# A change to a kernel

A Trainium2 kernel in Tile for eight cores. Each change is traced through the code before it is run; then its result is given, and at the end why.

## The inputs

From the reference program:

~~~python
kernel_name = 'mk_prb_d1_jaxref_r4_65530d'
_drawn_inputs = setup_float32
def setup_float32(seed: int=0):
    np.random.seed(seed)
    _w = jnp.asarray
    def _L0_attn_setup():
        import jax, jax.numpy as jnp
        import numpy as np
        B, S, D_MODEL, N_HEADS = (2, 512, 512, 16)
        HEAD_DIM = D_MODEL // N_HEADS
        ROPE_BASE = 10000.0
        def _rope_cos_sin(seq_len, head_dim, dtype):
            inv_freq = 1.0 / ROPE_BASE ** (jnp.arange(0, head_dim, 2, dtype=jnp.float32) / head_dim)
            t = jnp.arange(seq_len, dtype=jnp.float32)
            freqs = jnp.outer(t, inv_freq)
            emb = jnp.concatenate([freqs, freqs], axis=-1)
            return (jnp.cos(emb).astype(dtype), jnp.sin(emb).astype(dtype))
        def _rotate_half(x):
            half = x.shape[-1] // 2
            return jnp.concatenate([-x[..., half:], x[..., :half]], axis=-1)
        def _apply_rope(q, k):
            cos, sin = _rope_cos_sin(q.shape[2], q.shape[3], q.dtype)
            cos = cos[None, None]
            sin = sin[None, None]
            q = q * cos + _rotate_half(q) * sin
            k = k * cos + _rotate_half(k) * sin
            return (q, k)
        key = jax.random.key(0)
        kx, kq, kk, kv, ko = jax.random.split(key, 5)
        s = 1.0 / np.sqrt(D_MODEL)
        return {'x': jax.random.normal(kx, (B, S, D_MODEL), dtype=jnp.float32), 'Wq': jax.random.normal(kq, (D_MODEL, D_MODEL), dtype=jnp.float32) * s, 'Wk': jax.random.normal(kk, (D_MODEL, D_MODEL), dtype=jnp.float32) * s, 'Wv': jax.random.normal(kv, (D_MODEL, D_MODEL), dtype=jnp.float32) * s, 'Wo': jax.random.normal(ko, (D_MODEL, D_MODEL), dtype=jnp.float32) * s}
    _L0_attn_in = _L0_attn_setup()
    def _L0_ffn_setup():
        import jax, jax.numpy as jnp
        import numpy as np
        NUM_EXPERTS_PER_TOK = 2
        key = jax.random.key(0)
        k1, k2, k3, k4 = jax.random.split(key, 4)
        B, S, D, O, E = (4, 512, 512, 512, 8)
        x = jax.random.normal(k1, (B, S, D), dtype=jnp.float32)
        gate_w = jax.random.normal(k2, (E, D), dtype=jnp.float32) * (1.0 / np.sqrt(D))
        expert_w = jax.random.normal(k3, (E, O, D), dtype=jnp.float32) * (1.0 / np.sqrt(D))
        expert_b = jax.random.normal(k4, (E, O), dtype=jnp.float32) * 0.01
        return {'x': x, 'gate_w': gate_w, 'expert_w': expert_w, 'expert_b': expert_b}
    _L0_ffn_in = _L0_ffn_setup()
    _d = {'L0_attn_x': _L0_attn_in['x'], 'L0_attn_Wq': _L0_attn_in['Wq'], 'L0_attn_Wk': _L0_attn_in['Wk'], 'L0_attn_Wv': _L0_attn_in['Wv'], 'L0_attn_Wo': _L0_attn_in['Wo'], 'L0_ffn_gate_w': _L0_ffn_in['gate_w'], 'L0_ffn_expert_w': _L0_ffn_in['expert_w'], 'L0_ffn_expert_b': _L0_ffn_in['expert_b']}
    _x0 = _d['L0_attn_x']
    _d['L0_attn_x'] = jax.random.normal(jax.random.fold_in(jax.random.key(0), 1), (8, 512, 512), dtype=_x0.dtype)
    del _x0
    return _d
def setup_float32(seed=0):
    import zlib
    import numpy as np
    out = dict(_drawn_inputs(seed))
    spreads = {}
    factors = {'L0_ffn_expert_b': 8.0}
    for name, (base, spread) in spreads.items():
        noise = np.random.default_rng([zlib.crc32(name.encode()), seed]).standard_normal(out[name].shape)
        drawn = base * np.exp(spread * noise) if base else spread * noise
        out[name] = jnp.asarray(drawn.astype(out[name].dtype))
    for name, factor in factors.items():
        out[name] = (out[name] * factor).astype(out[name].dtype)
    return out
def setup_inputs():
    return {k: jnp.asarray(v).astype(jnp.bfloat16) for k, v in setup_float32(0).items()}
~~~

## The kernel

This version passes the check below.

~~~python
import numpy as np
from concourse import mybir
from concourse.libnrt import (
    PhysicalAddress,
    get_dma_mask_from_physical,
    logical_to_physical_core_id,
)
DT = mybir.dt
BF = DT.bfloat16
FH = DT.float16
F32 = DT.float32
I32 = DT.int32
U16 = DT.uint16
AF = mybir.ActivationFunctionType
ALU = mybir.AluOpType
ET = mybir.EngineType
AX = mybir.AxisListType
S, D, H, HD, E = 512, 512, 16, 32, 8
NT = S // 128
def input_shard_spec():
    return {"L0_attn_x": (("core_a", "core_b", "hbm"), None, None)}
def _rope_tables():
    import ml_dtypes
    inv = 1.0 / 10000.0 ** (np.arange(0, HD, 2, dtype=np.float32) / HD)
    fr = np.outer(np.arange(S, dtype=np.float32), inv)
    emb = np.concatenate([fr, fr], axis=-1).T
    t = np.concatenate([np.tile(np.cos(emb), (4, 1)), np.tile(np.sin(emb), (4, 1))], axis=1)
    return t.astype(ml_dtypes.bfloat16)
def _mats():
    import ml_dtypes
    perm = np.zeros((128, 128), np.float32)
    for q in range(4):
        for o in range(32):
            if o < 16:
                perm[32 * q + o + 16, 32 * q + o] = -1.0
            else:
                perm[32 * q + o - 16, 32 * q + o] = 1.0
    ident = np.eye(128, dtype=np.float32)
    before = np.triu(np.ones((128, 128), np.float32), 1)
    ones = np.ones((128, 128), np.float32)
    return np.concatenate([ident, perm, before, ones], axis=1).astype(ml_dtypes.bfloat16)
def _consts():
    import ml_dtypes
    sel = np.zeros((128, 8, 128), np.float32)
    for e in range(8):
        sel[e, e, :] = 1.0
    io8 = np.tile(np.arange(8, dtype=np.float32), (128, 1))
    t = np.concatenate([_rope_tables().astype(np.float32), sel.reshape(128, 1024), io8], axis=1)
    return t.astype(ml_dtypes.bfloat16)
def kernel(tc, ins, outs):
    nc = tc.nc
    x_d = ins["L0_attn_x"]
    out = outs[0]
    v, sc, g, pe = nc.vector, nc.scalar, nc.gpsimd, nc.tensor
    d_mats = nc.inline_tensor(_mats())
    d_cst = nc.inline_tensor(_consts())
    scale = 1.0 / float(np.sqrt(np.float32(HD)))
    with (
        tc.sbuf_pool(name="sb", bufs=1) as sb,
        tc.sbuf_pool(name="wk", bufs=3) as wk,
        tc.psum_pool(name="pss", bufs=2) as pss,
        tc.psum_pool(name="psm", bufs=2) as psm,
        tc.psum_pool(name="pso", bufs=2) as pso,
    ):
        every = sb.tile([128, E, NT, D], BF, name="every")
        x = sb.tile([128, NT, D], BF, name="x")
        xr = x_d[0].rearrange("(t p) d -> p t d", p=128)
        mats = sb.tile([128, 512], BF, name="mats")
        cst = sb.tile([128, 2056], BF, name="cst")
        gw = sb.tile([8, D], BF, name="gw")
        eb = sb.tile([8, D], BF, name="eb")
        wT = {}
        xT = sb.tile([128, 4, S], BF, name="xT")
        def load(k, src):
            wT[k] = sb.tile([128, 4, 512], BF, name="w" + str(k))
            nc.sync.dma_start_transpose(out=wT[k][:], in_=src)
        sc.preload_act_table_set("natural_log_exp_and_others")
        nc.sync.dma_start(out=x[:, 0:1], in_=xr[:, 0:1])
        nc.scalar.dma_start(out=x[:, 1:2], in_=xr[:, 1:2])
        nc.sync.dma_start(out=x[:, 2:3], in_=xr[:, 2:3])
        nc.scalar.dma_start(out=x[:, 3:4], in_=xr[:, 3:4])
        nc.scalar.dma_start(out=mats[:], in_=d_mats[:, :])
        load("Wq", ins["L0_attn_Wq"][:, :])
        load("Wk", ins["L0_attn_Wk"][:, :])
        nc.sync.dma_start(out=cst[:], in_=d_cst[:, :])
        nc.sync.dma_start(out=gw[:], in_=ins["L0_ffn_gate_w"][:, :])
        nc.sync.dma_start_transpose(out=xT[:], in_=x_d[0])
        load("Wv", ins["L0_attn_Wv"][:, :])
        nc.sync.dma_start(out=eb[:], in_=ins["L0_ffn_expert_b"][:, :])
        for e in range(E):
            load(e, ins["L0_ffn_expert_w"][e])
            if e == 4:
                load("Wo", ins["L0_attn_Wo"][:, :])
        cos, sin = cst[:, 0:512], cst[:, 512:1024]
        sel = cst[0:8, 1024:2048].rearrange("p (e m) -> p e m", e=8)
        io8 = cst[:, 2048:2056]
        idn, perm, before, ones = (mats[:, 128 * k : 128 * k + 128] for k in range(4))
        warm = sb.tile([128, 512], BF, name="warm")
        v.memset(warm[:].bitcast(F32), 0.0)
        pw = pso.tile([128, S], F32, name="pw", tag="o")
        for k in range(14):
            pe.matmul(pw[:], lhsT=warm[:, 0:128], rhs=warm[:], start=True, stop=True)
        eps = sb.tile([128, 1], F32, name="eps")
        v.memset(eps[:], 1e-5)
        onef = sb.tile([128, 128], F32, name="onef")
        g.memset(onef[:], 1.0)
        xnT = sb.tile([128, 4, S], BF, name="xnT")
        st = sb.tile([128, NT, 6], F32, name="st")
        mv = sb.tile([128, NT, 2], F32, name="mv")
        rs = sb.tile([128, NT], F32, name="rs")
        nm = sb.tile([128, NT], F32, name="nm")
        for t in range(NT):
            v.bn_stats(st[:, t, :], x[:, t, :])
            v.bn_aggr(mv[:, t, :], st[:, t, :])
            sc.activation(rs[:, t : t + 1], mv[:, t, 1:2], AF.Ln, bias=eps[:])
            sc.activation(rs[:, t : t + 1], rs[:, t : t + 1], AF.Exp, scale=-0.5)
            xn = wk.tile([128, D], BF, name="xn")
            v.tensor_scalar(xn[:], x[:, t, :], mv[:, t, 0:1], rs[:, t : t + 1], op0=ALU.subtract, op1=ALU.mult)
            tp = psm.tile([128, 4, 128], BF, name="tp", tag="m")
            for d in range(4):
                pe.transpose(tp[:, d, :], xn[:, d * 128 : d * 128 + 128], idn)
            sc.activation(xnT[:, :, t * 128 : t * 128 + 128], tp[:], AF.Copy)
        v.tensor_scalar(nm[:], mv[:, :, 0], -1.0, None, op0=ALU.mult)
        qk = sb.tile([128, 4, 2, S], BF, name="qk")
        for z, w in enumerate((wT["Wq"], wT["Wk"])):
            for oo in range(2):
                pq = pss.tile([128, 2, S], F32, name="pq", tag="s")
                for b in range(2):
                    for d in range(4):
                        c0 = (2 * oo + b) * 128
                        pe.matmul(pq[:, b, :], lhsT=w[:, d, c0 : c0 + 128], rhs=xnT[:, d, :], start=d == 0, stop=d == 3)
                for b in range(2):
                    qs = wk.tile([128, S], BF, name="qs")
                    sc.activation(qs[:], pq[:, b], AF.Copy)
                    t1 = wk.tile([128, S], BF, name="t1")
                    t2 = wk.tile([128, S], BF, name="t2")
                    v.tensor_tensor(t2[:], qs[:], sin, op=ALU.mult)
                    g.tensor_tensor(t1[:], qs[:], cos, op=ALU.mult)
                    pr = pso.tile([128, S], F32, name="pr", tag="o")
                    pe.matmul(pr[:], lhsT=perm, rhs=t2[:], start=True, stop=True)
                    v.tensor_tensor(qk[:, 2 * oo + b, z], pr[:], t1[:], op=ALU.add)
        gT = sb.tile([128, 4, 8], BF, name="gT")
        tg = psm.tile([128, 4, 8], BF, name="tg", tag="m")
        for d in range(4):
            pe.transpose(tg[:, d, :], gw[:, d * 128 : d * 128 + 128], idn[0:8, 0:8])
        v.tensor_copy(gT[:], tg[:])
        pl = psm.tile([128, NT + 1, E], F32, name="pl", tag="m")
        for d in range(4):
            pe.matmul(pl[:, NT, :], lhsT=ones, rhs=gT[:, d, :], start=d == 0, stop=d == 3)
        for t in range(NT):
            for d in range(4):
                pe.matmul(pl[:, t, :], lhsT=xT[:, d, t * 128 : t * 128 + 128], rhs=gT[:, d, :], start=d == 0, stop=d == 3)
        gs = sb.tile([128, E], F32, name="gs")
        v.tensor_copy(gs[:], pl[:, NT, :])
        L = sb.tile([128, NT, E], F32, name="L")
        top = sb.tile([128, NT, 8], F32, name="top")
        ti = sb.tile([128, NT, 8], U16, name="ti")
        for t in range(NT):
            v.scalar_tensor_tensor(L[:, t, :], gs[:], nm[:, t : t + 1], pl[:, t, :], op0=ALU.mult, op1=ALU.add)
            v.max(top[:, t, :], L[:, t, :])
            v.max_index(ti[:, t, :], top[:, t, :], L[:, t, :])
        shp = [128, NT, E]
        w12 = sb.tile([128, 2, NT], F32, name="w12")
        e2 = sb.tile([128, NT], F32, name="e2")
        v.tensor_tensor(e2[:], top[:, :, 1], top[:, :, 0], op=ALU.subtract)
        v.tensor_tensor(e2[:], e2[:], rs[:], op=ALU.mult)
        sc.activation(e2[:], e2[:], AF.Exp)
        v.tensor_scalar(w12[:, 0], e2[:], 1.0, None, op0=ALU.add)
        v.reciprocal(w12[:, 0], w12[:, 0])
        v.tensor_tensor(w12[:, 1], e2[:], w12[:, 0], op=ALU.mult)
        wg = sb.tile([128, NT, E], BF, name="wg")
        oh = sb.tile([128, 2, NT, E], F32, name="oh")
        for k in range(2):
            v.tensor_tensor(oh[:, k], io8[:, None, :].to_broadcast(shp), ti[:, :, k : k + 1].to_broadcast(shp), op=ALU.is_equal)
            v.tensor_tensor(oh[:, k], oh[:, k], w12[:, k, :, None].to_broadcast(shp), op=ALU.mult)
        v.tensor_tensor(wg[:], oh[:, 0], oh[:, 1], op=ALU.add)
        wgT = sb.tile([8, S], BF, name="wgT")
        tw = psm.tile([8, S], BF, name="tw", tag="m")
        for t in range(NT):
            pe.transpose(tw[:, t * 128 : t * 128 + 128], wg[:, t, :], idn)
        v.tensor_copy(wgT[:], tw[:])
        V = sb.tile([128, NT, H, HD + 1], BF, name="V")
        g.memset(V[:, :, :, HD : HD + 1], 1.0)
        for t in range(NT):
            pv = psm.tile([128, D], F32, name="pv", tag="m")
            for d in range(4):
                pe.matmul(pv[:], lhsT=xnT[:, d, t * 128 : t * 128 + 128], rhs=wT["Wv"][:, d, :], start=d == 0, stop=d == 3)
            sc.activation(V[:, t, :, 0:HD], pv[:].rearrange("p (h d) -> p h d", d=HD), AF.Copy)
        xs = []
        for e in range(E):
            pb = pso.tile([128, S], F32, name="pb", tag="o")
            pe.matmul(pb[:], lhsT=sel[:, e, :], rhs=wgT[:], start=True, stop=True)
            wb = wk.tile([128, S], BF, name="wb")
            sc.activation(wb[:], pb[:], AF.Copy)
            xe = sb.tile([128, 4, S], BF, name="xe%d" % e)
            eng = g if e in (2, 5, 7) else v
            eng.tensor_tensor(xe[:], xnT[:], wb[:, None, :].to_broadcast([128, 4, S]), op=ALU.mult)
            xs.append(xe)
        for t in range(NT):
            g.memset(every[:, :, t].bitcast(F32), 0.0)
        mine = sb.tile([128, NT, D], BF, name="mine")
        sums = sb.tile([128, NT, H], F32, name="sums")
        aTs = sb.tile([128, NT, 4, 128], BF, name="aTs")
        def transposed(i, at):
            tpa = psm.tile([128, 4, 128], BF, name="tpa", tag="m")
            atf = at[:].rearrange("p h d -> p (h d)")
            for d in range(4):
                pe.transpose(tpa[:, d, :], atf[:, d * 128 : d * 128 + 128], idn)
            v.tensor_copy(aTs[:, i], tpa[:])
        def attention(i):
            n = (i + 1) * 128
            at = wk.tile([128, H, HD], BF, name="at")
            for z in range(2):
                av = psm.tile([128, 8, HD + 1], F32, name="av", tag="m")
                for hp in range(4 * z, 4 * z + 4):
                    o, r = hp // 2, hp % 2
                    ps = pss.tile([128, 2, 512], F32, name="ps", tag="s")
                    for j in range(i + 1):
                        for hh in range(2):
                            p0 = 32 * (2 * r + hh)
                            pe.matmul(
                                ps[:, hh, j * 128 : j * 128 + 128],
                                lhsT=qk[p0 : p0 + 32, o, 1, j * 128 : j * 128 + 128],
                                rhs=qk[p0 : p0 + 32, o, 0, i * 128 : i * 128 + 128],
                                start=True,
                                stop=True,
                                tile_position=(p0, 0),
                            )
                    pT = wk.tile([128, 2, 512], BF, name="pT")
                    sc.activation(pT[:, :, 0:n], ps[:, :, 0:n], AF.Exp, scale=scale)
                    g.affine_select(
                        out=pT[:, :, i * 128 : n],
                        in_=pT[:, :, i * 128 : n],
                        pattern=[[0, 2], [1, 128]],
                        compare_op=ALU.is_ge,
                        fill=0.0,
                        base=0,
                        channel_multiplier=-1,
                    )
                    for hh in range(2):
                        h = 2 * hp + hh
                        for j in range(i + 1):
                            pe.matmul(
                                av[:, h % 8, :],
                                lhsT=pT[:, hh, j * 128 : j * 128 + 128],
                                rhs=V[:, j, h, :],
                                start=j == 0,
                                stop=j == i,
                            )
                sm = sums[:, i, 8 * z : 8 * z + 8]
                v.tensor_copy(sm[:, :, None], av[:, :, HD : HD + 1])
                rc = wk.tile([128, 8], F32, name="rc")
                v.reciprocal(rc[:], sm)
                v.tensor_tensor(at[:, 8 * z : 8 * z + 8, :], av[:, :, 0:HD], rc[:, :, None].to_broadcast([128, 8, HD]), op=ALU.mult)
            transposed(i, at)
        def safe_attention(i):
            n = (i + 1) * 128
            at = wk.tile([128, H, HD], BF, name="at")
            for h in range(H):
                o, p0 = h // 4, 32 * (h % 4)
                ps = pss.tile([128, 2, 512], F32, name="ps", tag="s")
                pe.matmul(
                    ps[:, 0, 0:n],
                    lhsT=qk[p0 : p0 + 32, o, 0, i * 128 : i * 128 + 128],
                    rhs=qk[p0 : p0 + 32, o, 1, 0:n],
                    start=True,
                    stop=True,
                    tile_position=(p0, 0),
                )
                sf = wk.tile([128, 512], F32, name="sf")
                sc.activation(sf[:, 0:n], ps[:, 0, 0:n], AF.Copy, scale=scale)
                g.affine_select(
                    out=sf[:, i * 128 : n],
                    in_=sf[:, i * 128 : n],
                    pattern=[[-1, 128]],
                    compare_op=ALU.is_ge,
                    fill=-3.0e38,
                    base=0,
                    channel_multiplier=1,
                )
                mx = wk.tile([128, 1], F32, name="mx")
                v.reduce_max(mx[:], sf[:, 0:n], axis=AX.X)
                v.tensor_scalar(sf[:, 0:n], sf[:, 0:n], mx[:], None, op0=ALU.subtract)
                P = wk.tile([128, 512], BF, name="P")
                sc.activation(P[:, 0:n], sf[:, 0:n], AF.Exp)
                tpp = psm.tile([128, 4, 128], BF, name="tpp", tag="m")
                for j in range(i + 1):
                    pe.transpose(tpp[:, j, :], P[:, j * 128 : j * 128 + 128], idn)
                PT = wk.tile([128, 4, 128], BF, name="PT")
                v.tensor_copy(PT[:, 0 : i + 1], tpp[:, 0 : i + 1])
                av = psm.tile([128, 8, HD + 1], F32, name="av", tag="m")
                for j in range(i + 1):
                    pe.matmul(av[:, 0, :], lhsT=PT[:, j, :], rhs=V[:, j, h, :], start=j == 0, stop=j == i)
                rc = wk.tile([128, 8], F32, name="rc")
                v.reciprocal(rc[:, 0:1], av[:, 0, HD : HD + 1])
                v.tensor_scalar(at[:, h, :], av[:, 0, 0:HD], rc[:, 0:1], None, op0=ALU.mult)
            transposed(i, at)
        def project(i, c0, c1):
            po = pso.tile([128, D], F32, name="po", tag="o")
            tsl = slice(i * 128, i * 128 + 128)
            for e in range(E):
                for d in range(4):
                    pe.matmul(po[:, c0:c1], lhsT=xs[e][:, d, tsl], rhs=wT[e][:, d, c0:c1], start=e == 0 and d == 0, stop=False)
            pe.matmul(po[:, c0:c1], lhsT=wgT[:, tsl], rhs=eb[:, c0:c1], start=False, stop=False)
            for d in range(4):
                pe.matmul(po[:, c0:c1], lhsT=aTs[:, i, d, :], rhs=wT["Wo"][:, d, c0:c1], start=False, stop=d == 3)
            v.tensor_tensor(mine[:, i, c0:c1], po[:, c0:c1], x[:, i, c0:c1], op=ALU.add)
        def send(cc, k, i, c0, c1):
            recv = cc.sems[k]
            for arm in tc.SwitchCoreId([ET.Pool], n=128):
                r = arm.logical % 8
                base = arm.logical - r
                phys = [logical_to_physical_core_id(base + q, arm.node_id_4) for q in range(8)]
                if r == 0:
                    if k == 0:
                        cc.wait_entry_barrier(synchronizes=[every[:]])
                    inc = sum(bin(get_dma_mask_from_physical(phys[q], phys[0])).count("1") for q in range(1, 8))
                    cc.wait_inc(recv, inc, acquire=[every[:, :, i, c0:c1]])
                else:
                    pa = PhysicalAddress.from_phys(phys[0])
                    cc.remote_dma(
                        every[:, r, i, c0:c1],
                        mine[:, i, c0:c1],
                        remote_sem=recv,
                        pid=pa.pnc,
                        routing_id=pa.rid,
                        dma_engine_mask=get_dma_mask_from_physical(phys[r], phys[0]),
                    )
            o_i = out[:, i * 128 : i * 128 + 128, c0:c1].rearrange("b p d -> p b d")
            nc.sync.dma_start(out=o_i[:, 0], in_=mine[:, i, c0:c1])
            nc.sync.dma_start(out=o_i[:, 1:8], in_=every[:, 1:8, i, c0:c1])
        group = [list(range(8))]
        flag = sb.tile([128, 1], F32, name="flag")
        flags = sb.tile([128, 8, 1], F32, name="flags")
        ri = sb.tile([128, 1], I32, name="ri")
        def check():
            ok = sb.tile([128, NT * H], F32, name="ok")
            oks = sb.tile([128, 1], F32, name="oks")
            sf = sums[:].rearrange("p t h -> p (t h)")
            v.tensor_scalar(ok[:], sf, 1e-25, None, op0=ALU.is_ge)
            v.scalar_tensor_tensor(ok[:], sf, 1e25, ok[:], op0=ALU.is_le, op1=ALU.mult)
            v.reduce_sum(oks[:], ok[:], axis=AX.X)
            pc = psm.tile([128, 1], F32, name="pc", tag="m")
            pe.matmul(pc[:], lhsT=onef[:], rhs=oks[:], start=True, stop=True)
            v.tensor_scalar(flag[:], pc[:], float(128 * NT * H) - 0.5, None, op0=ALU.is_lt)
        with tc.collective(replica_groups=group, shared_outs=[every[:], flags[:]], sems=NT + 2) as cc:
            attention(0)
            attention(1)
            project(0, 0, 512)
            send(cc, 0, 0, 0, 512)
            attention(2)
            project(1, 0, 512)
            send(cc, 1, 1, 0, 512)
            attention(3)
            check()
            project(2, 0, 512)
            send(cc, 2, 2, 0, 512)
            cc.remote_dma_broadcast_einops(flags[:], flag[:], remote_sem=cc.sems[NT + 1], repeat="R p f -> S p R f")
            cc.wait_inc(cc.sems[NT + 1], 16, acquire=[flags[:]])
            v.reduce_sum(flag[:], flags[:].rearrange("p r f -> p (r f)"), axis=AX.X)
            v.tensor_copy(ri[:], flag[:])
            project(3, 0, 256)
            send(cc, 3, 3, 0, 256)
            project(3, 256, 512)
            send(cc, 4, 3, 256, 512)
        rv = nc.values_load(ri[0:1, 0:1], min_val=0, max_val=8)
        with tc.If(rv > 0):
            for i in range(NT):
                safe_attention(i)
                project(i, 0, 512)
            with tc.collective(replica_groups=group, shared_outs=[every[:]], sems=1) as cc2:
                cc2.remote_dma_broadcast_einops(every[:], mine[:], remote_sem=cc2.sems[0], repeat="R p t d -> S p R t d")
                cc2.wait_inc(cc2.sems[0], 16, acquire=[every[:]])
            nc.sync.dma_start(out=out.rearrange("b (t p) d -> p b t d", p=128), in_=every[:])
~~~

## The check

Each version is built for the chip and then run in the instruction-level simulator with its race detector on. The run must end, and the outputs must be finite and agree with the reference within bounds. A version can fail by a data race, a semaphore race, a deadlock, NaN or inf, wrong values, a read of memory that it has not written, or a refusal by the build. The simulator fills memory that was never written with NaN and refuses most reads of bytes that still belong to an earlier tile. Tile gives a tile its slot at its first write; tiles of one tag take their slots in the order in which the code first writes them, while other ready work may be reordered; a deadlock over slots is found when the kernel is built.

## Change 1, to the kernel above

~~~diff
--- before.py
+++ after.py
@@ -81,10 +81,10 @@
         nc.scalar.dma_start(out=x[:, 3:4], in_=xr[:, 3:4])
         nc.scalar.dma_start(out=mats[:], in_=d_mats[:, :])
         load("Wq", ins["L0_attn_Wq"][:, :])
-        load("Wk", ins["L0_attn_Wk"][:, :])
         nc.sync.dma_start(out=cst[:], in_=d_cst[:, :])
         nc.sync.dma_start(out=gw[:], in_=ins["L0_ffn_gate_w"][:, :])
         nc.sync.dma_start_transpose(out=xT[:], in_=x_d[0])
+        load("Wk", ins["L0_attn_Wk"][:, :])
         load("Wv", ins["L0_attn_Wv"][:, :])
         nc.sync.dma_start(out=eb[:], in_=ins["L0_ffn_expert_b"][:, :])
         for e in range(E):
@@ -114,6 +114,7 @@
             v.bn_aggr(mv[:, t, :], st[:, t, :])
             sc.activation(rs[:, t : t + 1], mv[:, t, 1:2], AF.Ln, bias=eps[:])
             sc.activation(rs[:, t : t + 1], rs[:, t : t + 1], AF.Exp, scale=-0.5)
+        for t in range(NT):
             xn = wk.tile([128, D], BF, name="xn")
             v.tensor_scalar(xn[:], x[:, t, :], mv[:, t, 0:1], rs[:, t : t + 1], op0=ALU.subtract, op1=ALU.mult)
             tp = psm.tile([128, 4, 128], BF, name="tp", tag="m")
@@ -121,83 +122,84 @@
                 pe.transpose(tp[:, d, :], xn[:, d * 128 : d * 128 + 128], idn)
             sc.activation(xnT[:, :, t * 128 : t * 128 + 128], tp[:], AF.Copy)
         v.tensor_scalar(nm[:], mv[:, :, 0], -1.0, None, op0=ALU.mult)
-        qk = sb.tile([128, 4, 2, S], BF, name="qk")
-        for z, w in enumerate((wT["Wq"], wT["Wk"])):
-            for oo in range(2):
-                pq = pss.tile([128, 2, S], F32, name="pq", tag="s")
-                for b in range(2):
-                    for d in range(4):
-                        c0 = (2 * oo + b) * 128
-                        pe.matmul(pq[:, b, :], lhsT=w[:, d, c0 : c0 + 128], rhs=xnT[:, d, :], start=d == 0, stop=d == 3)
-                for b in range(2):
-                    qs = wk.tile([128, S], BF, name="qs")
-                    sc.activation(qs[:], pq[:, b], AF.Copy)
-                    t1 = wk.tile([128, S], BF, name="t1")
-                    t2 = wk.tile([128, S], BF, name="t2")
-                    v.tensor_tensor(t2[:], qs[:], sin, op=ALU.mult)
-                    g.tensor_tensor(t1[:], qs[:], cos, op=ALU.mult)
-                    pr = pso.tile([128, S], F32, name="pr", tag="o")
-                    pe.matmul(pr[:], lhsT=perm, rhs=t2[:], start=True, stop=True)
-                    v.tensor_tensor(qk[:, 2 * oo + b, z], pr[:], t1[:], op=ALU.add)
         gT = sb.tile([128, 4, 8], BF, name="gT")
-        tg = psm.tile([128, 4, 8], BF, name="tg", tag="m")
-        for d in range(4):
-            pe.transpose(tg[:, d, :], gw[:, d * 128 : d * 128 + 128], idn[0:8, 0:8])
-        v.tensor_copy(gT[:], tg[:])
-        pl = psm.tile([128, NT + 1, E], F32, name="pl", tag="m")
-        for d in range(4):
-            pe.matmul(pl[:, NT, :], lhsT=ones, rhs=gT[:, d, :], start=d == 0, stop=d == 3)
-        for t in range(NT):
-            for d in range(4):
-                pe.matmul(pl[:, t, :], lhsT=xT[:, d, t * 128 : t * 128 + 128], rhs=gT[:, d, :], start=d == 0, stop=d == 3)
-        gs = sb.tile([128, E], F32, name="gs")
-        v.tensor_copy(gs[:], pl[:, NT, :])
+        shp = [128, NT, E]
         L = sb.tile([128, NT, E], F32, name="L")
         top = sb.tile([128, NT, 8], F32, name="top")
         ti = sb.tile([128, NT, 8], U16, name="ti")
-        for t in range(NT):
-            v.scalar_tensor_tensor(L[:, t, :], gs[:], nm[:, t : t + 1], pl[:, t, :], op0=ALU.mult, op1=ALU.add)
-            v.max(top[:, t, :], L[:, t, :])
-            v.max_index(ti[:, t, :], top[:, t, :], L[:, t, :])
-        shp = [128, NT, E]
         w12 = sb.tile([128, 2, NT], F32, name="w12")
         e2 = sb.tile([128, NT], F32, name="e2")
-        v.tensor_tensor(e2[:], top[:, :, 1], top[:, :, 0], op=ALU.subtract)
-        v.tensor_tensor(e2[:], e2[:], rs[:], op=ALU.mult)
-        sc.activation(e2[:], e2[:], AF.Exp)
-        v.tensor_scalar(w12[:, 0], e2[:], 1.0, None, op0=ALU.add)
-        v.reciprocal(w12[:, 0], w12[:, 0])
-        v.tensor_tensor(w12[:, 1], e2[:], w12[:, 0], op=ALU.mult)
+        gs = sb.tile([128, E], F32, name="gs")
         wg = sb.tile([128, NT, E], BF, name="wg")
         oh = sb.tile([128, 2, NT, E], F32, name="oh")
-        for k in range(2):
-            v.tensor_tensor(oh[:, k], io8[:, None, :].to_broadcast(shp), ti[:, :, k : k + 1].to_broadcast(shp), op=ALU.is_equal)
-            v.tensor_tensor(oh[:, k], oh[:, k], w12[:, k, :, None].to_broadcast(shp), op=ALU.mult)
-        v.tensor_tensor(wg[:], oh[:, 0], oh[:, 1], op=ALU.add)
         wgT = sb.tile([8, S], BF, name="wgT")
-        tw = psm.tile([8, S], BF, name="tw", tag="m")
-        for t in range(NT):
-            pe.transpose(tw[:, t * 128 : t * 128 + 128], wg[:, t, :], idn)
-        v.tensor_copy(wgT[:], tw[:])
-        V = sb.tile([128, NT, H, HD + 1], BF, name="V")
-        g.memset(V[:, :, :, HD : HD + 1], 1.0)
-        for t in range(NT):
-            pv = psm.tile([128, D], F32, name="pv", tag="m")
-            for d in range(4):
-                pe.matmul(pv[:], lhsT=xnT[:, d, t * 128 : t * 128 + 128], rhs=wT["Wv"][:, d, :], start=d == 0, stop=d == 3)
-            sc.activation(V[:, t, :, 0:HD], pv[:].rearrange("p (h d) -> p h d", d=HD), AF.Copy)
-        xs = []
-        for e in range(E):
-            pb = pso.tile([128, S], F32, name="pb", tag="o")
+        def gate_weights():
+            tg = psm.tile([128, 4, 8], BF, name="tg", tag="m")
+            for d in range(4):
+                pe.transpose(tg[:, d, :], gw[:, d * 128 : d * 128 + 128], idn[0:8, 0:8])
+            v.tensor_copy(gT[:], tg[:])
+        def gate():
+            pl = psm.tile([128, NT + 1, E], F32, name="pl", tag="m")
+            for d in range(4):
+                pe.matmul(pl[:, NT, :], lhsT=ones, rhs=gT[:, d, :], start=d == 0, stop=d == 3)
+            for t in range(NT):
+                for d in range(4):
+                    pe.matmul(pl[:, t, :], lhsT=xT[:, d, t * 128 : t * 128 + 128], rhs=gT[:, d, :], start=d == 0, stop=d == 3)
+            v.tensor_copy(gs[:], pl[:, NT, :])
+            for t in range(NT):
+                v.scalar_tensor_tensor(L[:, t, :], gs[:], nm[:, t : t + 1], pl[:, t, :], op0=ALU.mult, op1=ALU.add)
+                v.max(top[:, t, :], L[:, t, :])
+                v.max_index(ti[:, t, :], top[:, t, :], L[:, t, :])
+            v.tensor_tensor(e2[:], top[:, :, 1], top[:, :, 0], op=ALU.subtract)
+            v.tensor_tensor(e2[:], e2[:], rs[:], op=ALU.mult)
+            sc.activation(e2[:], e2[:], AF.Exp)
+            v.tensor_scalar(w12[:, 0], e2[:], 1.0, None, op0=ALU.add)
+            v.reciprocal(w12[:, 0], w12[:, 0])
+            v.tensor_tensor(w12[:, 1], e2[:], w12[:, 0], op=ALU.mult)
+            for k in range(2):
+                v.tensor_tensor(oh[:, k], io8[:, None, :].to_broadcast(shp), ti[:, :, k : k + 1].to_broadcast(shp), op=ALU.is_equal)
+                v.tensor_tensor(oh[:, k], oh[:, k], w12[:, k, :, None].to_broadcast(shp), op=ALU.mult)
+            v.tensor_tensor(wg[:], oh[:, 0], oh[:, 1], op=ALU.add)
+        def gate_transposed():
+            tw = psm.tile([8, S], BF, name="tw", tag="m")
+            for t in range(NT):
+                pe.transpose(tw[:, t * 128 : t * 128 + 128], wg[:, t, :], idn)
+            v.tensor_copy(wgT[:], tw[:])
+        xs = [sb.tile([128, 4, S], BF, name="xe%d" % e) for e in range(E)]
+        def scaled(e):
+            pb = psm.tile([128, S], F32, name="pb", tag="m")
             pe.matmul(pb[:], lhsT=sel[:, e, :], rhs=wgT[:], start=True, stop=True)
             wb = wk.tile([128, S], BF, name="wb")
             sc.activation(wb[:], pb[:], AF.Copy)
-            xe = sb.tile([128, 4, S], BF, name="xe%d" % e)
-            eng = g if e in (2, 5, 7) else v
-            eng.tensor_tensor(xe[:], xnT[:], wb[:, None, :].to_broadcast([128, 4, S]), op=ALU.mult)
-            xs.append(xe)
-        for t in range(NT):
-            g.memset(every[:, :, t].bitcast(F32), 0.0)
+            v.tensor_tensor(xs[e][:], xnT[:], wb[:, None, :].to_broadcast([128, 4, S]), op=ALU.mult)
+        qk = sb.tile([128, 4, 2, S], BF, name="qk")
+        t12 = {}
+        def qk_product(z, oo):
+            w = wT["Wk" if z else "Wq"]
+            pq = pss.tile([128, 2, S], F32, name="pq", tag="s")
+            for b in range(2):
+                for d in range(4):
+                    c0 = (2 * oo + b) * 128
+                    pe.matmul(pq[:, b, :], lhsT=w[:, d, c0 : c0 + 128], rhs=xnT[:, d, :], start=d == 0, stop=d == 3)
+                qs = wk.tile([128, S], BF, name="qs")
+                sc.activation(qs[:], pq[:, b], AF.Copy)
+                t1 = wk.tile([128, S], BF, name="t1")
+                t2 = wk.tile([128, S], BF, name="t2")
+                v.tensor_tensor(t2[:], qs[:], sin, op=ALU.mult)
+                g.tensor_tensor(t1[:], qs[:], cos, op=ALU.mult)
+                t12[z, 2 * oo + b] = t1, t2
+        def rotate(z, o):
+            t1, t2 = t12[z, o]
+            pr = pso.tile([128, S], F32, name="pr", tag="o")
+            pe.matmul(pr[:], lhsT=perm, rhs=t2[:], start=True, stop=True)
+            v.tensor_tensor(qk[:, o, z], pr[:], t1[:], op=ALU.add)
+        V = sb.tile([128, NT, H, HD + 1], BF, name="V")
+        g.memset(V[:, :, :, HD : HD + 1], 1.0)
+        def values(t):
+            pv = psm.tile([128, D], F32, name="pv", tag="m")
+            for d in range(4):
+                pe.matmul(pv[:], lhsT=xnT[:, d, t * 128 : t * 128 + 128], rhs=wT["Wv"][:, d, :], start=d == 0, stop=d == 3)
+            sc.activation(V[:, t, :, 0:HD], pv[:].rearrange("p (h d) -> p h d", d=HD), AF.Copy)
         mine = sb.tile([128, NT, D], BF, name="mine")
         sums = sb.tile([128, NT, H], F32, name="sums")
         aTs = sb.tile([128, NT, 4, 128], BF, name="aTs")
@@ -207,52 +209,57 @@
             for d in range(4):
                 pe.transpose(tpa[:, d, :], atf[:, d * 128 : d * 128 + 128], idn)
             v.tensor_copy(aTs[:, i], tpa[:])
-        def attention(i):
+        ats, avs, pTs = {}, {}, {}
+        def scores(i, hp):
             n = (i + 1) * 128
-            at = wk.tile([128, H, HD], BF, name="at")
-            for z in range(2):
-                av = psm.tile([128, 8, HD + 1], F32, name="av", tag="m")
-                for hp in range(4 * z, 4 * z + 4):
-                    o, r = hp // 2, hp % 2
-                    ps = pss.tile([128, 2, 512], F32, name="ps", tag="s")
-                    for j in range(i + 1):
-                        for hh in range(2):
-                            p0 = 32 * (2 * r + hh)
-                            pe.matmul(
-                                ps[:, hh, j * 128 : j * 128 + 128],
-                                lhsT=qk[p0 : p0 + 32, o, 1, j * 128 : j * 128 + 128],
-                                rhs=qk[p0 : p0 + 32, o, 0, i * 128 : i * 128 + 128],
-                                start=True,
-                                stop=True,
-                                tile_position=(p0, 0),
-                            )
-                    pT = wk.tile([128, 2, 512], BF, name="pT")
-                    sc.activation(pT[:, :, 0:n], ps[:, :, 0:n], AF.Exp, scale=scale)
-                    g.affine_select(
-                        out=pT[:, :, i * 128 : n],
-                        in_=pT[:, :, i * 128 : n],
-                        pattern=[[0, 2], [1, 128]],
-                        compare_op=ALU.is_ge,
-                        fill=0.0,
-                        base=0,
-                        channel_multiplier=-1,
+            o, r = hp // 2, hp % 2
+            ps = pss.tile([128, 2, 512], F32, name="ps", tag="s")
+            for j in range(i + 1):
+                for hh in range(2):
+                    p0 = 32 * (2 * r + hh)
+                    pe.matmul(
+                        ps[:, hh, j * 128 : j * 128 + 128],
+                        lhsT=qk[p0 : p0 + 32, o, 1, j * 128 : j * 128 + 128],
+                        rhs=qk[p0 : p0 + 32, o, 0, i * 128 : i * 128 + 128],
+                        start=True,
+                        stop=True,
+                        tile_position=(p0, 0),
                     )
-                    for hh in range(2):
-                        h = 2 * hp + hh
-                        for j in range(i + 1):
-                            pe.matmul(
-                                av[:, h % 8, :],
-                                lhsT=pT[:, hh, j * 128 : j * 128 + 128],
-                                rhs=V[:, j, h, :],
-                                start=j == 0,
-                                stop=j == i,
-                            )
+            pT = wk.tile([128, 2, 512], BF, name="pT")
+            sc.activation(pT[:, :, 0:n], ps[:, :, 0:n], AF.Exp, scale=scale)
+            g.affine_select(
+                out=pT[:, :, i * 128 : n],
+                in_=pT[:, :, i * 128 : n],
+                pattern=[[0, 2], [1, 128]],
+                compare_op=ALU.is_ge,
+                fill=0.0,
+                base=0,
+                channel_multiplier=-1,
+            )
+            pTs[i, hp] = pT
+        def mix(i, hp):
+            z, pT = hp // 4, pTs.pop((i, hp))
+            if hp == 0:
+                ats[i] = wk.tile([128, H, HD], BF, name="at")
+            if hp % 4 == 0:
+                avs[i, z] = psm.tile([128, 8, HD + 1], F32, name="av", tag="m")
+            av, at = avs[i, z], ats[i]
+            for hh in range(2):
+                h = 2 * hp + hh
+                for j in range(i + 1):
+                    pe.matmul(
+                        av[:, h % 8, :],
+                        lhsT=pT[:, hh, j * 128 : j * 128 + 128],
+                        rhs=V[:, j, h, :],
+                        start=j == 0,
+                        stop=j == i,
+                    )
+            if hp % 4 == 3:
                 sm = sums[:, i, 8 * z : 8 * z + 8]
                 v.tensor_copy(sm[:, :, None], av[:, :, HD : HD + 1])
                 rc = wk.tile([128, 8], F32, name="rc")
                 v.reciprocal(rc[:], sm)
                 v.tensor_tensor(at[:, 8 * z : 8 * z + 8, :], av[:, :, 0:HD], rc[:, :, None].to_broadcast([128, 8, HD]), op=ALU.mult)
-            transposed(i, at)
         def safe_attention(i):
             n = (i + 1) * 128
             at = wk.tile([128, H, HD], BF, name="at")
@@ -295,13 +302,21 @@
                 v.reciprocal(rc[:, 0:1], av[:, 0, HD : HD + 1])
                 v.tensor_scalar(at[:, h, :], av[:, 0, 0:HD], rc[:, 0:1], None, op0=ALU.mult)
             transposed(i, at)
-        def project(i, c0, c1):
-            po = pso.tile([128, D], F32, name="po", tag="o")
-            tsl = slice(i * 128, i * 128 + 128)
-            for e in range(E):
-                for d in range(4):
-                    pe.matmul(po[:, c0:c1], lhsT=xs[e][:, d, tsl], rhs=wT[e][:, d, c0:c1], start=e == 0 and d == 0, stop=False)
-            pe.matmul(po[:, c0:c1], lhsT=wgT[:, tsl], rhs=eb[:, c0:c1], start=False, stop=False)
+        pos = {}
+        def moe(e, i, c0, c1):
+            if e == 0:
+                pos[i, c0] = pso.tile([128, D], F32, name="po", tag="o")
+            for d in range(4):
+                pe.matmul(
+                    pos[i, c0][:, c0:c1],
+                    lhsT=xs[e][:, d, i * 128 : i * 128 + 128],
+                    rhs=wT[e][:, d, c0:c1],
+                    start=e == 0 and d == 0,
+                    stop=False,
+                )
+        def complete(i, c0, c1):
+            po = pos.pop((i, c0))
+            pe.matmul(po[:, c0:c1], lhsT=wgT[:, i * 128 : i * 128 + 128], rhs=eb[:, c0:c1], start=False, stop=False)
             for d in range(4):
                 pe.matmul(po[:, c0:c1], lhsT=aTs[:, i, d, :], rhs=wT["Wo"][:, d, c0:c1], start=False, stop=d == 3)
             v.tensor_tensor(mine[:, i, c0:c1], po[:, c0:c1], x[:, i, c0:c1], op=ALU.add)
@@ -344,30 +359,81 @@
             pe.matmul(pc[:], lhsT=onef[:], rhs=oks[:], start=True, stop=True)
             v.tensor_scalar(flag[:], pc[:], float(128 * NT * H) - 0.5, None, op0=ALU.is_lt)
         with tc.collective(replica_groups=group, shared_outs=[every[:], flags[:]], sems=NT + 2) as cc:
-            attention(0)
-            attention(1)
-            project(0, 0, 512)
-            send(cc, 0, 0, 0, 512)
-            attention(2)
-            project(1, 0, 512)
-            send(cc, 1, 1, 0, 512)
-            attention(3)
-            check()
-            project(2, 0, 512)
-            send(cc, 2, 2, 0, 512)
-            cc.remote_dma_broadcast_einops(flags[:], flag[:], remote_sem=cc.sems[NT + 1], repeat="R p f -> S p R f")
-            cc.wait_inc(cc.sems[NT + 1], 16, acquire=[flags[:]])
-            v.reduce_sum(flag[:], flags[:].rearrange("p r f -> p (r f)"), axis=AX.X)
-            v.tensor_copy(ri[:], flag[:])
-            project(3, 0, 256)
-            send(cc, 3, 3, 0, 256)
-            project(3, 256, 512)
-            send(cc, 4, 3, 256, 512)
+            with tc.manual_schedule(engines={ET.PE}):
+                gate_weights()
+                qk_product(0, 0)
+                qk_product(0, 1)
+                rotate(0, 0)
+                rotate(0, 1)
+                gate()
+                qk_product(1, 0)
+                rotate(0, 2)
+                rotate(0, 3)
+                qk_product(1, 1)
+                gate_transposed()
+                rotate(1, 0)
+                rotate(1, 1)
+                scaled(0)
+                scaled(1)
+                values(0)
+                scaled(2)
+                values(1)
+                rotate(1, 2)
+                rotate(1, 3)
+                scaled(3)
+                values(2)
+                scaled(4)
+                values(3)
+                scaled(5)
+                for t in range(NT):
+                    g.memset(every[:, :, t].bitcast(F32), 0.0)
+                units = [(i, hp) for i in range(NT) for hp in range(8)]
+                fill = [(1, scaled, (6,)), (1, scaled, (7,))]
+                for e in range(E):
+                    fill += [(4, moe, (e, 0, 0, 512)), (4, moe, (e, 1, 0, 512))]
+                fill += [(5, complete, (0, 0, 512)), (0, send, (cc, 0, 0, 0, 512))]
+                fill += [(5, complete, (1, 0, 512)), (0, send, (cc, 1, 1, 0, 512))]
+                fill += [(4, moe, (e, 2, 0, 512)) for e in range(E)]
+                fill += [(2, moe, (e, 3, 0, 256)) for e in range(E)]
+                fill += [(5, complete, (2, 0, 512)), (0, send, (cc, 2, 2, 0, 512))]
+                rest = [(2, moe, (e, 3, 256, 512)) for e in range(E)]
+                total = float(sum(f[0] for f in fill))
+                done = 0.0
+                scores(*units[0])
+                scores(*units[1])
+                for u, (i, hp) in enumerate(units):
+                    while fill and done < total * (u + 1) / len(units):
+                        c, f, a = fill.pop(0)
+                        f(*a)
+                        done += c
+                    mix(i, hp)
+                    if u + 2 < len(units):
+                        scores(*units[u + 2])
+                    if hp == 1 and i > 0:
+                        transposed(i - 1, ats[i - 1])
+                for c, f, a in fill:
+                    f(*a)
+                check()
+                cc.remote_dma_broadcast_einops(flags[:], flag[:], remote_sem=cc.sems[NT + 1], repeat="R p f -> S p R f")
+                cc.wait_inc(cc.sems[NT + 1], 16, acquire=[flags[:]])
+                v.reduce_sum(flag[:], flags[:].rearrange("p r f -> p (r f)"), axis=AX.X)
+                v.tensor_copy(ri[:], flag[:])
+                for c, f, a in rest[0:5]:
+                    f(*a)
+                transposed(3, ats[3])
+                complete(3, 0, 256)
+                send(cc, 3, 3, 0, 256)
+                for c, f, a in rest[5:]:
+                    f(*a)
+                complete(3, 256, 512)
+                send(cc, 4, 3, 256, 512)
         rv = nc.values_load(ri[0:1, 0:1], min_val=0, max_val=8)
         with tc.If(rv > 0):
             for i in range(NT):
                 safe_attention(i)
-                project(i, 0, 512)
+                for e in range(E):
+                    moe(e, i, 0, 512)
+                complete(i, 0, 512)
             with tc.collective(replica_groups=group, shared_outs=[every[:]], sems=1) as cc2:
                 cc2.remote_dma_broadcast_einops(every[:], mine[:], remote_sem=cc2.sems[0], repeat="R p t d -> S p R t d")
                 cc2.wait_inc(cc2.sems[0], 16, acquire=[every[:]])
~~~

### Trace

1. Hunks in order. (a) The Wk transposing load moves behind cst, gw and xT on the sync queue. (b) The LN loop splits into a statistics loop and a normalise/transpose loop (xn tag; psm tag "m"). (c) Gate, scaling, q/k, rotation and values become functions; pb moves from pso tag "o" to psm tag "m"; all xe products go to the vector engine; t1/t2 are held in t12 from product to rotation. (d) attention splits into scores and mix, with pTs, avs, ats. (e) project splits into moe and complete, with pos. (f) The body sits in the collective under manual_schedule for PE, with the every memset inside and a weighted fill list. (g) The fallback calls moe and complete.

2. Load order. Transposes all stay on nc.sync, so one stream issues them. wT["Wk"] is defined before qk_product(1, 0) is traced. Nothing is lost here.

3. LN split. mv, rs and st are indexed by t and all written in the first loop. xn has 3 slots, and each frees after its four PE transposes. tp has two "m" slots, freed by the Copy into xnT. All four tp come before tg. This closes.

4. PSUM space. pss: [128, 2, 512] F32 is 4 KiB, two banks, times 2 is four banks. psm: pb and pv are 2 KiB, times 2 is two banks. pso: two banks. That is eight, which fits the 8 banks exactly.

5. Can t1/t2 with three slots deadlock against the fixed PE order? qk_product(0, 0) writes pair 1 and 2, qk_product(0, 1) writes 3 and needs a slot for 4. Pair 4 waits for pair 1, freed by rotate(0, 0): `pe.matmul(pr[:], lhsT=perm, rhs=t2[:]...)` and the vector add. On PE that matmul follows only the pq matmuls of (0, 1), which need pq slot 2, not pair 4. So it runs and frees pair 1. Pairs 5 and 6 wait for rotate(0, 1) and rotate(0, 2); the PE order is qk_product(1, 0), rotate(0, 2), and pq 3 needs only the qs copies 1 and 2. Pairs 7 and 8 wait for rotate(0, 3) and rotate(1, 0), of which rotate(0, 3) precedes qk_product(1, 1) on PE. For pair 8, pq 4's matmuls need only pq 2 read by qs 3 and qs 4; qs 4 needs qs 1 consumed. rotate(1, 0) follows without needing pair 8. No cycle.

6. Tag "m". The order is tg, pl, tw, pb0, pb1, pv0, pb2, and so on. Each is drained by one engine copy. In the main loop an av lives from hp % 4 == 0 to 3, leaving one slot for tpa, drained at once. tpa at hp == 1 coexists with one av. No hold of both slots appears.

7. Tags pT, ps, at. scores(u+2) is traced after mix(u), so pT holds at most three; ps has two, drained by Exp. at(i-1) lives until transposed(i-1) at hp == 1 of the next i, and at(i) is first written at hp == 3, so one of three slots is held at a time. Closed.

8. Tag "o". po(0) and po(1) take both slots; po(2) comes after complete(0); po(3, 0) follows and takes po(1)'s slot; po(3, 256) comes after complete(2). Every pr is earlier. Closed.

9. xs. scaled(0..5) run before the loop; scaled(6), scaled(7) lead fill, ahead of moe(6, ...) and moe(7, ...). All eight have writers first.

10. Does every complete(i) find aTs[:, i] written? The writer is `v.tensor_copy(aTs[:, i], tpa[:])` in transposed(i), called at the end of the loop body when `hp == 1 and i > 0`: transposed(0) at u = 9, transposed(1) at u = 17, transposed(2) at u = 25. The fill loop stands at the head of the body, before mix and transposed.

11. The fill weights: 2 for scaled, 16 × 4 = 64 for moe 0 and 1, 5 + 5 for complete, 32 for moe 2, 16 for moe 3, 5 for complete(2). Total 129. The limit at u is 129 (u + 1) / 32.
   - u = 0: limit 4.03. scaled(6) gives 1, scaled(7) gives 2, moe(0, 0) gives 6; stop.
   - u = 15: limit 64.5. done is 62, one moe gives 66; all 16 are issued.
   - u = 16: limit 68.53. 66 is below, so complete(0) runs and done is 71; stop. transposed(0) was at u = 9, so this one is in order.
   - u = 17: limit 72.56. 71 is below, so send 0 runs with cost 0; done is still 71, so complete(1) runs and done is 76; stop.

12. Hence at u = 17, which is (i, hp) = (2, 1), complete(1) is traced before `transposed(i - 1, ats[i - 1])` of the same iteration. Its matmul `lhsT=aTs[:, i, d, :]` with i = 1 reads bytes whose only write in the program up to that point is missing: aTs is one bufs=1 tile, and only aTs[:, 0] has been written. Tile derives dependences from access history, so the later copy becomes a write after this read, not its producer. PE is held to program order by manual_schedule, so no reordering can rescue it. The unwritten SBUF bytes are NaN in the simulator and, if the read itself is let through, would flow through po into mine[:, 1].

13. complete(2): after complete(1) done is 76, moe 2 raises it to 108, moe 3 to 124. 124 < limit first holds at u + 1 = 31, u = 30, after transposed(2) at u = 25. complete(3) follows transposed(3, ats[3]) explicitly. Only i = 1 is out of order.

14. The memset of every now sits inside the collective, while peers write every[:, r]. Whether the entry signal comes after it depends on lines of the builder not printed; the Trainium skill does not say. It remains an open, weaker suspicion.

15. send 0 comes after complete(0), and mine[:, 0] is written there. check() follows the last mix, and sums is complete by then. flag depends only on sums, so NaN in mine[:, 1] would not itself trigger the fallback; the fallback would in any case run after the bad read.

16. Weighing: the slot orders close, the memset placement is only possible trouble, and the read of aTs[:, 1] before its write is certain on every schedule. The forecast is a failure by reading never-written memory in complete(1), with NaN in output rows 128 to 255 as its visible consequence if the read itself is let through.

Verdict before the run: it reads memory that it has not written, or goes out of bounds (chance of passing: 3 in 100).

### Result

The version read memory that it had not written, or went out of bounds.

~~~text
concourse.bass_interp.WorkerFailure: Worker process crashed during simulation: 1 (exit code 1), 2 (exit code 1), 3 (exit code 1), 4 (exit code 1), 5 (exit code 1), 6 (exit code 1), 7 (exit code 1), 8 (exit code 1)
Worker 1 raised RuntimeError: Attempt to read data for sbuf tensor aTs_250 (id: 59) accessed memory that's uninitialized
(The other workers' errors are in this exception's `raised`, and on stderr.)
~~~

## Trying a fix

Step 12 found this fault: the uninitialized sbuf tensor aTs_250 of the message is aTs, read by complete(1) at u = 17 before transposed(1). A repair must trace that transpose first; heading the loop body with it leaves the fill weights alone.

~~~diff
--- before.py
+++ after.py
@@ -403,4 +403,6 @@
                 scores(*units[1])
                 for u, (i, hp) in enumerate(units):
+                    if hp == 1 and i > 0:
+                        transposed(i - 1, ats[i - 1])
                     while fill and done < total * (u + 1) / len(units):
                         c, f, a = fill.pop(0)
@@ -410,6 +412,4 @@
                     if u + 2 < len(units):
                         scores(*units[u + 2])
-                    if hp == 1 and i > 0:
-                        transposed(i - 1, ats[i - 1])
                 for c, f, a in fill:
                     f(*a)
~~~

The transposes now head u = 9, 17 and 25, after each at is whole at u = 7, 15 and 23; the completes come at u = 16, 17 and 30. At each head one av holds a slot of tag "m" and tpa takes the other, so no new cycle appears. The chief risk was hidden before: the memset of every inside the collective may race with peers' writes if the ready signal precedes it. Chance of passing: 70 in 100.

The patched version failed with a data race.

~~~text
concourse.bass_interp.WorkerRaceCondition: Worker process crashed during simulation: 1 (exit code 1)
Worker 1 raised bass_rust.RaceCondition: Multi-core race on every_111: prior op issued by core 0, current op issued by core 3 (detected on core 0)
WRITE(every_111) without proper synchronization with prior op WRITE(every_111) which is core 0 Pool instruction #19, but this WRITE is only synchronized with core 0 Pool instructions through #12.
Prior Instruction I-478 :  PL Memset wait:S[DMAHOSTGEN0_88]>=16 out=[dt.float32@every_111_set:[[8192, 128], [1024, 8], [1, 256]]] mode=Const constant=0  layer=timed_kernel
[cut]
~~~

### A second try, on top of the first

The run shows that the first fault is gone: the read of aTs passed, and another fault that it hid now shows. The message reports a write issued by core 3 into every_111 on core 0, ordered only behind core 0's Pool instructions through #12, while the prior Memset, I-478, is Pool instruction #19. Change 1 moved `g.memset(every[:, :, t].bitcast(F32), 0.0)` inside the collective that shares every, where step 14 had suspected it. A peer's `cc.remote_dma(every[:, r, i, c0:c1], ...)` is ordered by core 0's readiness for the collective, which likely reflects only the accesses traced before entry. A repair can put all four memsets before that readiness. Placing them directly ahead of `with tc.collective` supplies this and leaves the interleaving alone. The message is cut after the prior instruction.

~~~diff
--- before.py
+++ after.py
@@ -359,4 +359,6 @@
             pe.matmul(pc[:], lhsT=onef[:], rhs=oks[:], start=True, stop=True)
             v.tensor_scalar(flag[:], pc[:], float(128 * NT * H) - 0.5, None, op0=ALU.is_lt)
+        for t in range(NT):
+            g.memset(every[:, :, t].bitcast(F32), 0.0)
         with tc.collective(replica_groups=group, shared_outs=[every[:], flags[:]], sems=NT + 2) as cc:
             with tc.manual_schedule(engines={ET.PE}):
@@ -386,6 +388,4 @@
                 values(3)
                 scaled(5)
-                for t in range(NT):
-                    g.memset(every[:, :, t].bitcast(F32), 0.0)
                 units = [(i, hp) for i in range(NT) for hp in range(8)]
                 fill = [(1, scaled, (6,)), (1, scaled, (7,))]
~~~

The memsets are again traced before the collective, as in the passing kernel, so the readiness of every should follow them and each peer's write should be ordered behind them. They depend on no other tile and take no rotating slot, so space and slot order stay as built. Remaining risks are a second race among the interleaved sends and the flags broadcast, or wrong values, which the stop at this race could have hidden. Chance of passing: 86 in 100.

The patched version passed the check.

The pass confirms that both faults are gone together; the first hunk alone failed, the second was not run alone, and the patched version was not run on a chip. The second try says that its message shows "the read of aTs passed", but that run stopped at the race and does not print whether `complete(1, 0, 512)` had run; only the last run shows the read mended. That readiness reflects accesses traced before entry was a guess at left-out lines, and the pass agrees with it. The patch cures both faults. It gives up only the zeroing inside the collective; the weighted interleaving stays. Tracing `complete(1, 0, 512)` and its send one trip later would likely mend the read too (not run).

## Why change 1 failed

Two rules decide the case. Tile takes a dependence from earlier accesses, so a reader traced before its only writers waits for none of them; the refusal of the unwritten bytes is the simulator's. In the first kernel `attention(1)`, which ends in `transposed(i, at)`, stands before `project(1, 0, 512)`.

The second rule is that a local write to bytes that peers are then to fill must be ordered before the signal on which they start writing, because a peer's write is ordered only behind what that signal covers. In the first kernel the memsets of `every` stand ahead of `with tc.collective`. Likely, since the builder's lines are not printed, the signal there waits for accesses traced before entry.

A chip would be harmed by the early read (not run): the matmul would take whatever those bytes hold, and output rows 128 to 255 would be wrong. A memset that lands late could also zero rows that a peer has already sent.

The trace in hindsight. The forecast was right, decided by steps 10 to 12; 129, 66, 71, 76 and u = 17 recount correctly, as does u = 30 for `complete(2)` in step 13.

Step 14 named the second fault, but as "an open, weaker suspicion", and step 16 called it "only possible trouble". The first try's result shows that it was real: the printed `cc.wait_entry_barrier(synchronizes=[every[:]])` did not order the memset before the peers' writes. The patched version has the memsets ahead of the collective.

Step 6 is false in "Each is drained by one engine copy": `pl` is read by `v.tensor_copy(gs[:], pl[:, NT, :])` and four `scalar_tensor_tensor` instructions, five reads in all. That the tag closes does not depend on this. "No hold of both slots appears" is too strong as well: a `tpa` at `hp == 1` fills the slot beside the live `av` until its copy frees it.

To carry over. When a cost-weighted list interleaves calls into a loop, compute the trip of each consumer and of its producer, and where both fall on one trip compare their places in the body: in Tile, a read traced before its only write gets no dependence on it. When work moves into a collective, check that each local write to bytes that peers also write is still ordered against theirs: what prepares those bytes goes before the signal on which peers start, and what reuses them after the wait for the peers' count.
